# A change to a kernel

A Trainium2 kernel in raw Bass. Each change is traced through the code before it is run; then its result is given, and at the end why.

## The inputs

From the reference program:

~~~python
kernel_name = 'mk_conv_attn_hybrid_d2_conv_nchw128_r4_58730a'
~~~

The reference program's inputs, by name, type and shape:

~~~text
x: float32 [8, 32, 16, 16]
L0_conv_w_dw: float32 [16, 1, 5, 5]
L0_conv_ln_w: float32 [16]
L0_conv_w_off: float32 [3, 16]
L0_conv_wq: float32 [32, 32]
L0_conv_wk: float32 [32, 32]
L0_conv_wv: float32 [32, 32]
L0_conv_wo: float32 [32, 32]
L0_conv_rpe: float32 [4, 31, 31]
L1_ffn_gate_w: float32 [16, 32]
L1_ffn_gate_b: float32 [16]
L1_ffn_weight1: float32 [16, 33, 128]
L1_ffn_weight2: float32 [16, 129, 32]
~~~

## The kernel

This version passes the check below. Parts that the changes do not touch are left out, as marked.

~~~python
from contextlib import ExitStack
import numpy as np
import concourse.bass as bass
from concourse import mybir
F32 = mybir.dt.float32
BF16 = mybir.dt.bfloat16
U32 = mybir.dt.uint32
ALU = mybir.AluOpType
ACT = mybir.ActivationFunctionType
AX = mybir.AxisListType
P = 128
B, C = 8, 32
IMG = 16
M = IMG * IMG
NHALF = M // P
G = 2
# ... lines 17 to 19 left out
KS, STRIDE, PAD = 5, 4, 2
# ... lines 21 to 27 left out
NE, HID = 16, 128
E4 = P // C
EQ = NE // E4
TOPK = 8
NT = 2
B4 = B // NT
# ... lines 34 to 41 stand in the diff
SCORE_BOUND = float(C)
TAKEN = -3e38
SQRT_SET, LN_EXP_SET, GELU_SET = 3, 6, 10
SHUT = 2.0 ** 40
# ... lines 46 to 51 left out
CONST_COLS, NCONST = columns(
    ("same_b", B), ("eps", 1), ("bound", 1), ("head", HG), ("ref_x", 1), ("at_row", 4), ("at_pixel", 3),
    ("points", 2 * N),
    ("ident", P), ("center", P), ("avg", P),
    ("same_b4", NT * B), ("minus_b4", B4), ("row_b", B), ("row_slot", E4), ("frac_x", IMG), ("steps", MAXSHIFT),
    ("shut", P), ("center_c", P))
CONST_CUTS = (0, CONST_COLS["ident"][0], CONST_COLS["same_b4"][0], CONST_COLS["shut"][0], NCONST)
# ... lines 59 to 100 left out
def build(nc, x_in, consts_in, weights_in, w1_in, w2_in, out):
    with ExitStack() as ctx:
        def sb(name, shape, dt=F32):
            return ctx.enter_context(nc.sbuf_tensor(name, shape, dt))
        def sem(name):
            return ctx.enter_context(nc.semaphore(name))
        ps = ctx.enter_context(nc.psum_tensor("ps", [P, 8 * 512], F32))
        def bank(n, cols=512):
            return ps[:, 512 * n:512 * n + cols]
# ... lines 110 to 114 left out
        def const(name):
            lo, hi = CONST_COLS[name]
            return cst[:, lo:hi]
# ... lines 118 to 120 left out
        ident, same_b = const("ident"), const("same_b")
# ... lines 122 to 132 left out
        gate_blk = sb("gate_blk", [P, NT, NE, B])
# ... lines 134 to 155 left out
        vo = sb("vo", [P, G, NT, B4 * C])
# ... lines 157 to 179 left out
        d_prob = sb("d_prob", [P, NHALF, 32, N])
        prob_t = sb("prob_t", [P, NHALF, G, NT, P])
        x_nat = sb("x_nat", [P, NT, M])
        wo_sum = sb("wo_sum", [P, G])
# ... lines 184 to 207 stand in the diff
        g_sum = sb("g_sum", [P, 1])
        g_rec = sb("g_rec", [P, 1])
        chosen = sb("chosen", [P, M])
        top = sb("top", [P, TOPK])
        rest = sb("rest", [P, M])
        rec_row = sb("rec_row", [C, P])
        row_rec = sb("row_rec", [P, B])
        picked_t = sb("picked_t", [P, NHALF, P])
        pooled = sb("pooled", [P, EQ, E4, B])
        hidden_blk = sb("hidden_blk", [P, EQ, E4, E4, B])
        out2_blk = sb("out2_blk", [P, B, C])
        y_sb = sb("y_sb", [P, NT, M])
        xnt_ps = bank(0).rearrange("p (h g c) -> p h g c", h=NHALF, g=G)
# ... lines 221 to 243 stand in the diff
        lg_ps = ps[:, 3072:4096].rearrange("p (h g t k j) -> p h g t k j", h=NHALF, g=G, t=NT, k=HG)
        hid_ps = bank(3, P).rearrange("p (q e b) -> p q e b", q=EQ, e=E4)
        first_banks, second_banks = [(2, 3), (4, 5)], (6, 7)
        late_ps = ps[:, 1024:3072].rearrange("p (b h q) -> p b h q", b=B4, h=NHALF)
        def banks(pair, cols):
            return ps[:, 512 * pair[0]:512 * pair[0] + 1024].rearrange("p (b q) -> p b q", b=2)[:, :, 0:cols]
# ... lines 250 to 261 left out
        xn_turned, xn_tok_copied, x_nat_loaded = sem("xn_turned"), sem("xn_tok_copied"), sem("x_nat_loaded")
# ... lines 263 to 274 left out
        vo_done, vo_copied = sem("vo_done"), sem("vo_copied")
# ... lines 276 to 280 left out
        d_exp_ready, d_rec_ready = sem("d_exp_ready"), sem("d_rec_ready")
        d_prob_ready = [sem(f"d_prob_ready{h}") for h in range(NHALF)]
        prob_turned, prob_copied, att_done = sem("prob_turned"), sem("prob_copied"), sem("att_done")
        ln_c_ready, ln_sq_ready, ln_ss_ready, ln_log_ready, ln_rstd_ready = (
# ... lines 285 to 297 stand in the diff
        pooled_done, pooled_ready, hidden_done = sem("pooled_done"), sem("pooled_ready"), sem("hidden_done")
        hidden_ready = sem("hidden_ready")
        out2_done, out2_ready = sem("out2_done"), sem("out2_ready")
        y_done, y_ready = sem("y_done"), sem("y_ready")
        def conv_view(g, i):
            rows = qpad_ps[g][:, STRIDE * i:STRIDE * i + KS, :]
            return bass.AP(tensor=rows.tensor, offset=rows.offset,
                           ap=[list(rows.ap[0]), [STRIDE, NK], [PADIMG, KS], [1, KS]])
# ... lines 306 to 310 left out
        def tap(engine, product, g, window, shift, weights, x0=0):
            return engine.tensor_tensor(
                product[:, g, :, :, x0:], window[:, :, x0 + shift:IMG + shift].rearrange("p (y h) x -> p h y x", h=HG),
                weights[:, g, x0:].unsqueeze(1).unsqueeze(1).to_broadcast([P, HG, IMG, IMG - x0]), ALU.mult)
        def centred_ps(h):
            return att_ps[h].rearrange("p (b c) -> p b c", b=B)
# ... lines 317 to 327 stand in the diff
                cols = slice(CONST_CUTS[n], CONST_CUTS[n + 1])
                sp.dma_start(cst[:, cols], consts_in[:, cols]).then_inc(const_loaded[n], 16)
            sp.dma_start(x_sb[:, 0, :], x_in[0]).then_inc(x_loaded[0], 16)
            load_const(0)
# ... lines 332 to 336 left out
            for t in range(NT):
                for b in range(B4):
                    sp.dma_start(x_nat[C * b:C * b + C, t, :],
                                 x_in[:, GC * (B4 * t + b):GC * (B4 * t + b) + GC, :]).then_inc(x_nat_loaded, 16)
            sp.wait_ge(y_ready, 1)
            sp.dma_start(out[0], y_sb[:, 0, :]).then_inc(stored, 16)
            sp.wait_ge(stored, 32)
        @block.gpsimd
        def _(pool):
            steps = [0]
            def link(ins):
                steps[0] += 1
# ... lines 349 to 354 stand in the diff
            def blocks(dst, src, n_groups, width):
                return nc.gpsimd.tensor_tensor(
                    dst, src.unsqueeze(2).to_broadcast([P, n_groups, B, width]),
                    same_b.unsqueeze(1).unsqueeze(3).to_broadcast([P, n_groups, B, width]), ALU.mult)
# ... lines 359 to 363 left out
            same_b4 = const("same_b4").rearrange("p (t b) -> p t b", t=NT)
            rpe = weight("rpe").rearrange("p (g k) -> p g k", g=G)
            nc.gpsimd.tensor_tensor(
                rpe_blk[:, :, :, :], rpe.unsqueeze(2).to_broadcast([P, G, 4, HG * RPAD]),
                const("minus_b4").unsqueeze(1).unsqueeze(3).to_broadcast([P, G, 4, HG * RPAD]),
                ALU.mult).then_inc(rpe_blk_ready, 1)
            link(nc.gpsimd.tensor_scalar(wk_s[:, :, :], wkvo[:, 0], QK_SCALE, None, ALU.mult))
# ... lines 371 to 374 left out
            nc.gpsimd.tensor_copy(back_to_n[:, :].rearrange("p (r x) -> p x r", x=NK),
                                  ident.rearrange("p (x r) -> p x r", x=NK)).then_inc(back_to_n_ready, 1)
            pool.wait_ge(off_n_ready, 1)
            for g in range(G):
                blocks(woblk[:, g].unsqueeze(1), wkvo[:, 2, g].unsqueeze(1), 1, C).then_inc(wkvo_ready, 1)
            nc.gpsimd.tensor_tensor(
                gate_blk[:, :, :, :], weight("gate_w").unsqueeze(1).unsqueeze(3).to_broadcast([P, NT, NE, B]),
                same_b4.unsqueeze(2).to_broadcast([P, NT, NE, B]), ALU.mult).then_inc(gate_blk_ready, 1)
# ... lines 383 to 388 left out
            nc.gpsimd.tensor_tensor(odd[:, :], odd_over[:, :], over[:, :, 2], ALU.add).then_inc(masks_ready, 1)
# ... lines 390 to 392 left out
            link(nc.gpsimd.tensor_tensor(dist[:, :, :], frac[:, :].unsqueeze(2).to_broadcast([P, G, IMG]),
                                         const("frac_x").unsqueeze(1).to_broadcast([P, G, IMG]), ALU.subtract))
            nc.gpsimd.tensor_scalar(tap_next[:, :, :], dist[:, :, :], 0.0, None, ALU.max)
            link(nc.gpsimd.tensor_scalar(tap_prev[:, :, :], dist[:, :, :], -1.0, 0.0, ALU.mult, ALU.max))
            pool.wait_ge(hat_smp_ready, 1)
            for h in range(NHALF):
                nc.gpsimd.tensor_tensor(w_smp[:, h], hat_smp[:, h], hat_smp[:, 2], ALU.mult).then_inc(w_smp_ready, 1)
            link(nc.gpsimd.tensor_tensor(tap_both[:, :, :], tap_next[:, :, :], tap_prev[:, :, :], ALU.add))
            nc.gpsimd.tensor_scalar(tap_here[:, :, :], tap_both[:, :, :], -1.0, 1.0, ALU.mult,
                                    ALU.add).then_inc(taps_ready, 1)
# ... lines 403 to 405 left out
            tap(nc.gpsimd, right, 0, win, 1, tap_next).then_inc(part_ready[0], 1)
            tap(nc.gpsimd, here, 0, win, 0, tap_here).then_inc(part_ready[0], 1)
            pool.wait_ge(wo_c_ready, 1)
            for g in range(G):
# ... lines 410 to 436 stand in the diff
            act.dma_start(wts[:, 0:WEIGHT_CUT], weights_in[:, 0:WEIGHT_CUT]).then_inc(weights_loaded[0], 16)
            def load_table(functions):
                nc.scalar.add_instruction(mybir.InstLoadActFuncSet(
# ... lines 440 to 444 left out
            nc.scalar.activation(gn_std[:, :], meanvar[:, :, 1], ACT.Sqrt, bias=const("eps")).then_inc(gn_std_ready, 1)
            def copy_q(g):
                act.wait_ge(off_ready, g + 1)
                nc.scalar.activation(q_sb[:, g].rearrange("p (y x) -> p y x", y=IMG), q_ps[g],
                                     ACT.Copy).then_inc(q_copied, 1)
            act.wait_ge(xn_turned, 1)
            nc.scalar.activation(xn_tok[:, :, :, :], xnt_ps, ACT.Copy, scale=0.5).then_inc(xn_tok_copied, 1)
            copy_q(0)
            act.wait_ge(centered, 1)
            nc.scalar.activation(off_sq[:, :], cen_ps, ACT.Square).then_inc(squared, 1)
            act.wait_ge(var_done, 1)
            nc.scalar.activation(off_std[:, :], var_ps, ACT.Sqrt, bias=const("eps")).then_inc(off_std_ready, 1)
# ... lines 457 to 465 left out
            def distance(a, k, axis, place):
                act.wait_ge(points_ready, axis + 1)
                return nc.scalar.activation(a[:, k], points[:, axis], ACT.Abs, bias=const(place)[:, k:k + 1],
                                            scale=-1.0)
# ... lines 470 to 474 left out
            nc.scalar.activation(hat_smp[:, :, :], a_smp[:, :, :], ACT.Relu, bias=1.0, scale=-1.0).then_inc(
                hat_smp_ready, 1)
            act.wait_ge(off_done, 4)
            nc.scalar.activation(half_tanh[:, :], off_ps[2], ACT.Tanh, scale=0.5).then_inc(half_tanh_ready, 1)
            load_table(LN_EXP_SET)
            act.wait_ge(shifts_done, 1)
            nc.scalar.activation(win[:, :, :], row_ps[0][:, :, 0:IMG + 1], ACT.Copy).then_inc(win_copied, 1)
            def copy_heads(w, ready):
                for hh in range(HG):
                    nc.scalar.activation(kv[:, w, :, :, hh], kv_ps[w].rearrange("p g (t j) -> p g t j", t=NT), ACT.Copy,
                                         scale=const("head")[:, hh:hh + 1]).then_inc(ready, 1)
# ... lines 486 to 488 left out
            nc.scalar.activation(d_exp[:, 0], d_sub[:, 0], ACT.Exp).then_inc(d_exp_ready, 1)
# ... lines 490 to 492 left out
            nc.scalar.activation(d_exp[:, 1], d_sub[:, 1], ACT.Exp).then_inc(d_exp_ready, 1)
            act.wait_ge(vo_done, 1)
            nc.scalar.activation(vo_c[:, :, :, :], voc_ps, ACT.Copy).then_inc(vo_copied, 1)
            for h in range(NHALF):
                act.wait_ge(prob_turned, h + 1)
# ... lines 498 to 508 stand in the diff
                                     scale=float(C) ** -0.5).then_inc(ln_sq_ready, 1)
            def keep_centred(h):
                nc.scalar.activation(ln_c[:, h], centred_ps(h), ACT.Copy).then_inc(ln_c_ready, 1)
            square_centred(0)
# ... lines 513 to 519 stand in the diff
            keep_centred(1)
            def exponent(dst, scores):
                return nc.scalar.activation(dst, scores, ACT.Exp, bias=const("bound"))
            for h in range(NHALF):
                act.wait_ge(scores_done, h + 1)
                exponent(e_tok[:, 0:2, h], banks(first_banks[h], M)).then_inc(exp_ready, 1)
            act.wait_ge(scores_done, 3)
            exponent(e_tok[:, 2:4].rearrange("p b h q -> p b (h q)"), banks(second_banks, 512)).then_inc(exp_ready, 1)
            act.wait_ge(scores_done, 4)
# ... lines 529 to 554 stand in the diff
            nc.scalar.activation(hidden_diagonal(), hid_ps, ACT.Gelu).then_inc(hidden_ready, 1)
            act.wait_ge(y_done, 2)
            nc.scalar.activation(y_sb[:, 1, :], y_ps[1], ACT.Copy).then_inc(act_step, 1)
            act.wait_ge(act_step, 1)
            act.dma_start(out[1], y_sb[:, 1, :]).then_inc(stored, 16)
        @block.tensor
        def _(pe):
            mm = nc.tensor.matmul
            def nx_rows(nx):
                return slice(nx * P // NK, (nx + 1) * P // NK)
            def keep_busy(wait, n_bank):
                for _ in range(BUSY[wait]):
                    mm(bank(n_bank, P), zeros[:, :], zeros[:, :], start=True, stop=True)
            pe.wait_ge(zeros_set, 1)
            keep_busy("xn_ready", 7)
# ... lines 570 to 584 left out
            mm(cen_ps, const("center"), off[:, :], start=True, stop=True).then_inc(centered, 1)
            pe.wait_ge(squared, 1)
            mm(var_ps, const("avg"), off_sq[:, :], start=True, stop=True).then_inc(var_done, 1)
# ... lines 588 to 662 left out
            pe.wait_ge(x_nat_loaded, 16 * B)
# ... lines 664 to 677 left out
            keep_busy("d_prob_ready", 0)
            for h in range(NHALF):
                pe.wait_ge(d_prob_ready[h], 1)
                for g in range(G):
                    for t in range(NT):
                        first = 2 * B * g + B * t
                        last = nc.tensor.transpose(
                            pt_ps[:, h, g, t], d_prob[:, h, first:first + B].rearrange("p b n -> p (b n)"), ident)
                last.then_inc(prob_turned, 1)
            keep_busy("prob_copied", 7)
            pe.wait_ge(vo_copied, 1)
            for h in range(NHALF):
                pe.wait_ge(prob_copied, h + 1)
                for t in range(NT):
                    for g in range(G):
                        last = mm(att_ps[h][:, P * t:P * t + P], prob_t[:, h, g, t], vo_c[:, g, t],
# ... lines 694 to 705 stand in the diff
                          stop=True, skip_group_check=True)
            def score_first(h):
                for b in range(2):
                    last = score(bank(first_banks[h][b], M), b, h)
                return last
            def score_second(h):
                for b in range(2, 4):
                    last = score(bank(second_banks[b - 2])[:, M * h:M * h + M], b, h, start=(h == 0))
# ... lines 714 to 810 stand in the diff
                          pooled[:, q].rearrange("p e b -> p (e b)"), start=False, stop=True,
                          skip_group_check=True)
# ... lines 813 to 819 stand in the diff
                    last = mm(out2_ps[E4 * B * q:E4 * B * q + E4 * B],
# ... lines 821 to 832 stand in the diff
            def link(ins):
                steps[0] += 1
                ins.then_inc(dve_step, 1)
                dve.wait_ge(dve_step, steps[0])
            tt = nc.vector.tensor_tensor
            ts = nc.vector.tensor_scalar
            stt = nc.vector.scalar_tensor_tensor
            reduce = nc.vector.tensor_reduce
            nc.vector.memset(zeros[:, :], 0.0).then_inc(zeros_set, 1)
            nc.vector.memset(ps[:, 1024:2048], 0.0).then_inc(qpad_zeroed, 1)
            for g in range(G):
                dve.wait_ge(x_loaded[g], 16)
                link(nc.vector.bn_stats(stats[:, g], x_sb[:, g]))
# ... lines 846 to 849 left out
            tt(wblk[:, 0, 0],
               wq[:, 0].rearrange("p (g o) -> p g o", g=G).unsqueeze(2).to_broadcast([P, G, B, GC]),
               same_b.unsqueeze(1).unsqueeze(3).to_broadcast([P, G, B, GC]), ALU.mult).then_inc(wq_ready, 1)
            dve.wait_ge(gn_std_ready, 1)
            link(nc.vector.reciprocal(gn_rstd[:, :], gn_std[:, :]))
            for g in range(G):
                ts(xn[:, g], x_sb[:, g], meanvar[:, g, 0:1], gn_rstd[:, g:g + 1], ALU.subtract,
                   ALU.mult).then_inc(xn_ready, 1)
            dw = weight("dw").rearrange("p (a b) -> p a b", a=KS).unsqueeze(1).to_broadcast([P, NK, KS, KS])
            for g in range(G):
# ... lines 860 to 863 left out
                reduce(off[:, g * N:(g + 1) * N], taps[:, g].rearrange("p i j k -> p (i j) k"), AX.X,
                       ALU.add).then_inc(off_ready, 1)
# ... lines 866 to 871 left out
            tt(off_nblk[:, :, :, :], off_wblk[:, :, :, :], off_rstd[:, :, :].unsqueeze(2).to_broadcast([P, G, B, N]),
               ALU.mult).then_inc(off_n_ready, 1)
            dve.wait_ge(weights_loaded[1], 16)
            link(reduce(wo_sum[:, :], wkvo[:, 2], AX.X, ALU.add))
            stt(out=wo_c[:, :, :], in0=wo_sum[:, :].unsqueeze(2).to_broadcast([P, G, C]), scalar=-1.0 / C,
                in1=wkvo[:, 2], op0=ALU.mult, op1=ALU.add).then_inc(wo_c_ready, 1)
            for axis in range(2):
                dve.wait_ge(tanh_ready, axis + 1)
                stt(out=points[:, axis].rearrange("p (q n) -> p q n", n=N),
                    in0=th[:, axis].rearrange("p (q n) -> p q n", n=N), scalar=OFFSET,
                    in1=const("points")[:, axis * N:(axis + 1) * N].unsqueeze(1).to_broadcast([P, G * B, N]),
                    op0=ALU.mult, op1=ALU.add).then_inc(points_ready, 1)
            for k in range(4):
                dve.wait_ge(a_rel_ready, k + 1)
                ts(minus_hat_rel[:, k], a_rel[:, k], -1.0, 0.0, ALU.add, ALU.min).then_inc(hat_rel_ready, 1)
# ... lines 887 to 900 left out
            stt(out=xs[:, :, :].rearrange("p g n -> p (g n)"), in0=half_tanh[:, :], scalar=1.0,
                in1=xs_ps.rearrange("p g n -> p (g n)"), op0=ALU.add, op1=ALU.mult).then_inc(xs_ready, 1)
# ... lines 903 to 910 left out
            for h in range(NHALF):
                dve.wait_ge(logits_done, h + 1)
                link(reduce(d_max[:, h], lg_rows[h], AX.X, ALU.max))
                tt(d_sub[:, h], lg_rows[h], d_max[:, h].unsqueeze(2).to_broadcast([P, 32, N]),
                   ALU.subtract).then_inc(d_sub_ready, 1)
            for h in range(NHALF):
                dve.wait_ge(d_exp_ready, h + 1)
                link(reduce(d_sum[:, h], d_exp[:, h], AX.X, ALU.add))
                if h == 0:
                    nc.vector.reciprocal(d_rec[:, h], d_sum[:, h]).then_inc(d_rec_ready, 1)
                else:
                    link(nc.vector.reciprocal(d_rec[:, h], d_sum[:, h]))
                    by_denominator(nc.vector, h).then_inc(d_prob_ready[h], 1)
            def by_token(a):
                return a.unsqueeze(2).to_broadcast([P, B, C])
# ... lines 926 to 932 stand in the diff
                tt(t1[:, h], centred_ps(h) if h else ln_c[:, h], by_token(ln_rstd[:, 0, h]),
# ... lines 934 to 964 stand in the diff
                tt(g_tok[:, h], raw_ps[:, h], ln_rstd[:, 1, h].unsqueeze(1).to_broadcast([P, NE, B]),
                   ALU.mult).then_inc(g_tok_ready, 1)
            dve.wait_ge(g_done, 1)
            link(nc.vector.max(top[:, :], g_ps[0]))
            ts(g_low[:, :], top[:, 0:1], -1.0, None, ALU.mult).then_inc(g_low_ready, 1)
            nc.vector.match_replace(rest[:, :], top[:, :], g_ps[0], TAKEN).then_inc(g_low_ready, 1)
            dve.wait_ge(g_low_ready, 2)
            dve.wait_ge(g_exp_ready, 1)
            for h in range(NHALF):
                tokens = slice(P * h, P * h + P)
                stt(out=chosen[:, tokens], in0=rest[:, tokens], scalar=0.5 * TAKEN, in1=g_exp[:, tokens],
                    op0=ALU.is_le, op1=ALU.mult).then_inc(chosen_ready, 1)
                if h == 0:
# ... lines 978 to 989 stand in the diff
                tt(pooled[C * e:C * e + C, :, e, :],
# ... lines 991 to 1003 stand in the diff
    from concourse.bass_utils import run_bass_kernel_spmd
    x_rows = np.ascontiguousarray(np.asarray(x).reshape(B, G, GC, M).transpose(1, 0, 2, 3).reshape(G, P, M))
    w = np.zeros((P, NWEIGHT), np.float32)
# ... lines 1007 to 1038 left out
~~~

## The check

Each version is built for the chip and then run in the instruction-level simulator with its race detector on. The run must end, and the outputs must be finite and agree with the reference within bounds. A version can fail by a data race, a semaphore race, a deadlock, NaN or inf, wrong values, a read of memory that it has not written, or a refusal by the build. The simulator fills memory that was never written with NaN and refuses most reads of bytes that still belong to an earlier tile.

## Change 1, to the kernel above

~~~diff
--- before.py
+++ after.py
@@ -34,8 +34,8 @@
 EPS = 1e-5
 BUSY = {
     "xn_ready": 45, "off_ready": 22, "off_blk_ready": 28, "w_smp_ready": 20, "xs_ready": 8,
-    "d_prob_ready": 0, "prob_copied": 3, "t1_ready": 20, "t1_copied": 7, "g_tok_ready": 8,
-    "chosen_ready": 14, "hidden_ready": 3, "out2_ready": 2,
+    "d_prob_ready": 0, "prob_copied": 3, "t1_ready": 2, "t1_second": 3, "g_low_ready": 8,
+    "chosen_ready": 8, "pooled_ready": 10, "hidden_ready": 3, "out2_ready": 4,
 }
 QK_SCALE = float(DH) ** -0.5
 OFFSET = 1.0 / NK * 0.5 * (IMG - 1)
@@ -184,24 +184,27 @@
         wo_c = sb("wo_c", [P, G, C])
         woblk_c = sb("woblk_c", [P, G, B, C])
         vo_c = sb("vo_c", [P, G, NT, B4 * C])
-        x2 = sb("x2", [P, NHALF, B, C])
         ln_c = sb("ln_c", [P, NHALF, B, C])
         u = sb("u", [P, NHALF, B, C])
         ln_sq = sb("ln_sq", [P, NHALF, B, C + 1])
-        ln_ss = sb("ln_ss", [P, 2, NHALF, B])
+        ln_ss = sb("ln_ss", [P, NHALF, B])
         ln_log = sb("ln_log", [P, 2, NHALF, B])
         ln_rstd = sb("ln_rstd", [P, 2, NHALF, B])
-        c_scaled = sb("c_scaled", [P, NHALF, B, C])
-        u_sq = sb("u_sq", [P, NHALF, B, C + 1])
+        ones = sb("ones", [P, C])
+        c_t = sb("c_t", [P, NT, M])
+        x_less_c = sb("x_less_c", [P, NT, M])
+        mean_t = sb("mean_t", [P, NT, M])
+        sum_c = sb("sum_c", [P, NT, M])
+        u_sq = sb("u_sq", [P, NT, M])
+        sum_sq = sb("sum_sq", [P, NT, M])
+        sum_log = sb("sum_log", [P, NT, M])
+        sum_rec = sb("sum_rec", [P, NT, M])
+        o_t = sb("o_t", [P, NT, M])
+        res_t = sb("res_t", [P, NT, M])
         t1 = sb("t1", [P, NHALF, B, C])
         t1_t = sb("t1_t", [P, NT, M])
         e_tok = sb("e_tok", [P, B, NHALF, M])
-        e_sum = sb("e_sum", [P, B, NHALF])
-        e_fold = sb("e_fold", [P, 2, 2, M // 2])
-        e_rec = sb("e_rec", [P, B, NHALF])
         ut = sb("ut", [P, NT, M])
-        o_n = sb("o_n", [P, NHALF, B, C])
-        t2 = sb("t2", [P, NHALF, B, C])
         g_tok = sb("g_tok", [P, NHALF, NE, B])
         g_low = sb("g_low", [P, 1])
         g_exp = sb("g_exp", [P, M])
@@ -221,23 +224,27 @@
         off_ps = [bank(n, G * B * N) for n in (0, 1, 4)]
         row_ps = [ps[:, 1024 * g:1024 * g + 1024].rearrange("p (r c) -> p r c", c=RPAD) for g in range(G)]
         pt_ps = ps[:, 0:1024].rearrange("p (h g t m) -> p h g t m", h=NHALF, g=G, t=NT)
-        t1t_ps = [bank(h, NT * P).rearrange("p (t m) -> p t m", t=NT) for h in range(NHALF)]
-        ot_ps = [bank(t, M) for t in range(NT)]
-        y_ps = [bank(t, M) for t in range(NT)]
+        t1t_ps = [bank(6 + h, NT * P).rearrange("p (t m) -> p t m", t=NT) for h in range(NHALF)]
+        conv_ps = bank(0).rearrange("p (t m) -> p t m", t=NT)
+        ct_ps = bank(1).rearrange("p (t m) -> p t m", t=NT)
+        sum_ps = [bank(n, M) for n in (1, 7)]
+        ot_ps = [bank(n, M) for n in (6, 0)]
+        ss_ps = ps[:, 5 * 512 + M:5 * 512 + M + NHALF * B].rearrange("p (h b) -> p h b", h=NHALF)
+        y_ps = [bank(n, M) for n in (1, 5)]
         qpad_ps = [bank(2 + g, PADIMG * PADIMG).rearrange("p (y x) -> p y x", y=PADIMG) for g in range(G)]
         q_ps = [qpad_ps[g][:, PAD:PAD + IMG, PAD:PAD + IMG] for g in range(G)]
         att_ps = [bank(2 + h, B * C) for h in range(NHALF)]
-        raw_ps = bank(6, NHALF * P).rearrange("p (h e b) -> p h e b", h=NHALF, e=NE)
-        g_ps = [bank(n, M) for n in (3, 7)]
+        raw_ps = bank(5, NHALF * P).rearrange("p (h e b) -> p h e b", h=NHALF, e=NE)
+        g_ps = [bank(n, M) for n in (3, 2)]
         xs_ps = bank(4, G * P).rearrange("p (g n) -> p g n", g=G)
         kv_ps = [bank(n, G * P).rearrange("p (g n) -> p g n", g=G) for n in (5, 4)]
         vo_ps = bank(5).rearrange("p (g t j) -> p g t j", g=G, t=NT)
         voc_ps = bank(4).rearrange("p (g t j) -> p g t j", g=G, t=NT)
-        u_ps = [bank(4 + t, NHALF * P).rearrange("p (h b c) -> p h b c", h=NHALF, b=B4) for t in range(NT)]
-        pickt_ps = [bank(n, P) for n in (4, 5)]
-        recrow_ps = bank(6, P)[0:C]
+        u_ps = bank(4).rearrange("p (t h b c) -> p t h b c", t=NT, h=NHALF, b=B4)
+        pickt_ps = [bank(n, P) for n in (4, 7)]
+        recrow_ps = bank(2, P)[0:C]
         out2_ps = bank(7, C)
-        pool_ps = bank(2, P)[0:C]
+        pool_ps = ps[0:C, 4 * 512 + M:4 * 512 + M + P]
         cen_ps = bank(6, G * N)
         var_ps = bank(7, G * N)
         tx_ps = ps[:, 7 * 512 + 64:7 * 512 + 64 + G]
@@ -285,13 +292,15 @@
             sem("ln_c_ready"), sem("ln_sq_ready"), sem("ln_ss_ready"), sem("ln_log_ready"), sem("ln_rstd_ready"))
         t1_ready, t1_turned = sem("t1_ready"), sem("t1_turned")
         t1_copied = [sem(f"t1_copied{h}") for h in range(NHALF)]
-        folded_ready = sem("folded_ready")
-        scores_done, exp_ready, e_sum_ready = sem("scores_done"), sem("exp_ready"), sem("e_sum_ready")
-        e_rec_ready = sem("e_rec_ready")
-        ut_done, ut_copied, u_turned, x2_ready = sem("ut_done"), sem("ut_copied"), sem("u_turned"), sem("x2_ready")
-        u_copied, raw_done, g_tok_ready, u_sum_ready = sem("u_copied"), sem("raw_done"), sem("g_tok_ready"), sem("u_sum_ready")
-        t2_ready, g_done = sem("t2_ready"), sem("g_done")
-        c_scaled_ready = [sem(f"c_scaled_ready{t}") for t in range(NT)]
+        ones_set, c_turned, c_copied = sem("ones_set"), sem("c_turned"), sem("c_copied")
+        conv_done, x_less_c_ready, mean_ready = sem("conv_done"), sem("x_less_c_ready"), sem("mean_ready")
+        scores_done, exp_ready = sem("scores_done"), sem("exp_ready")
+        sums_done, sum_c_ready, ot_done, ut_ready = sem("sums_done"), sem("sum_c_ready"), sem("ot_done"), sem("ut_ready")
+        sum_sq_ready, u_sq_ready, ss_done = sem("sum_sq_ready"), sem("u_sq_ready"), sem("ss_done")
+        sum_log_ready, sum_rec_ready = sem("sum_log_ready"), sem("sum_rec_ready")
+        o_t_ready, res_ready = sem("o_t_ready"), sem("res_ready")
+        u_turned, u_copied, raw_done, g_tok_ready = sem("u_turned"), sem("u_copied"), sem("raw_done"), sem("g_tok_ready")
+        g_done = sem("g_done")
         g_low_ready, g_exp_ready = sem("g_low_ready"), sem("g_exp_ready")
         chosen_ready, picked_turned, picked_copied = sem("chosen_ready"), sem("picked_turned"), sem("picked_copied")
         g_rec_ready, rec_spread = sem("g_rec_ready"), sem("rec_spread")
@@ -317,11 +326,6 @@
         def by_denominator(engine, h):
             return engine.tensor_tensor(d_prob[:, h], d_exp[:, h], d_rec[:, h].unsqueeze(2).to_broadcast([P, 32, N]),
                                         ALU.mult)
-        def scale_by_sum(engine, t):
-            batches = slice(B4 * t, B4 * t + B4)
-            return engine.tensor_tensor(
-                c_scaled[:, :, batches], ln_c[:, :, batches],
-                e_sum[:, batches].rearrange("p b h -> p h b").unsqueeze(3).to_broadcast([P, NHALF, B4, C]), ALU.mult)
         @block.sync
         def _(sp):
             def load_const(n):
@@ -349,6 +353,7 @@
                 ins.then_inc(pool_step, 1)
                 pool.wait_ge(pool_step, steps[0])
             nc.gpsimd.memset(ln_sq[:, :, :, C:C + 1], EPS).then_inc(eps_set, 1)
+            nc.gpsimd.memset(ones[:, :], 1.0).then_inc(ones_set, 1)
             nc.gpsimd.memset(left[:, :, :, :, 0:1], 0.0).then_inc(left_edge_zeroed, 1)
             nc.gpsimd.memset(pooled[:, :, :, :], 0.0).then_inc(pooled_zeroed, 1)
             nc.gpsimd.memset(hidden_blk[:, :, :, :, :], 0.0).then_inc(hidden_zeroed, 1)
@@ -410,27 +415,10 @@
                 blocks(woblk_c[:, g].unsqueeze(1), wo_c[:, g].unsqueeze(1), 1, C).then_inc(wkvo_ready, 1)
             pool.wait_ge(d_rec_ready, 1)
             by_denominator(nc.gpsimd, 0).then_inc(d_prob_ready[0], 1)
-            def fold(n, e):
-                return nc.gpsimd.tensor_tensor(e_fold[:, n], e[:, :, 0:M // 2], e[:, :, M // 2:], ALU.add)
-            pool.wait_ge(exp_ready, 3)
-            fold(0, e_tok[:, 3]).then_inc(folded_ready, 1)
-            pool.wait_ge(exp_ready, 4)
-            fold(1, e_tok[:, 6:8, 0]).then_inc(folded_ready, 1)
-            pool.wait_ge(ln_c_ready, NHALF)
-            pool.wait_ge(e_sum_ready, NHALF + 2)
-            scale_by_sum(nc.gpsimd, 0).then_inc(c_scaled_ready[0], 1)
-            pool.wait_ge(u_copied, NT)
-            pool.wait_ge(ln_rstd_ready, NHALF + 1)
-            for h in range(NHALF):
-                nc.gpsimd.tensor_tensor(t2[:, h], u[:, h], ln_rstd[:, 1, h].unsqueeze(2).to_broadcast([P, B, C]),
-                                        ALU.mult).then_inc(t2_ready, 1)
-            pool.wait_ge(e_rec_ready, 1)
-            for h in range(NHALF):
-                last = nc.gpsimd.tensor_tensor(
-                    o_n[:, h], u[:, h], e_rec[:, :, h].unsqueeze(2).to_broadcast([P, B, C]), ALU.mult)
-            link(last)
-            for h in range(NHALF):
-                nc.gpsimd.tensor_tensor(x2[:, h], o_n[:, h], ln_c[:, h], ALU.subtract).then_inc(x2_ready, 1)
+            pool.wait_ge(x_nat_loaded, 16 * B)
+            pool.wait_ge(c_copied, NT)
+            nc.gpsimd.tensor_tensor(x_less_c[:, :, :], x_nat[:, :, :], c_t[:, :, :], ALU.subtract).then_inc(
+                x_less_c_ready, 1)
         @block.scalar
         def _(act):
             act.dma_start(x_sb[:, 1, :], x_in[1]).then_inc(x_loaded[1], 16)
@@ -498,11 +486,11 @@
                 nc.scalar.activation(prob_t[:, h], pt_ps[:, h], ACT.Copy).then_inc(prob_copied, 1)
             act.wait_ge(vo_done, 2)
             nc.scalar.activation(vo[:, :, :, :], vo_ps, ACT.Copy).then_inc(vo_copied, 1)
-            def inverse_root(k, h):
-                act.wait_ge(ln_ss_ready, NHALF * k + h + 1)
-                nc.scalar.activation(ln_log[:, k, h], ln_ss[:, k, h], ACT.Ln).then_inc(ln_log_ready, 1)
-                act.wait_ge(ln_log_ready, NHALF * k + h + 1)
-                nc.scalar.activation(ln_rstd[:, k, h], ln_log[:, k, h], ACT.Exp, scale=-0.5).then_inc(ln_rstd_ready, 1)
+            def inverse_root(h):
+                act.wait_ge(ln_ss_ready, h + 1)
+                nc.scalar.activation(ln_log[:, 0, h], ln_ss[:, h], ACT.Ln).then_inc(ln_log_ready, 1)
+                act.wait_ge(ln_log_ready, h + 1)
+                nc.scalar.activation(ln_rstd[:, 0, h], ln_log[:, 0, h], ACT.Exp, scale=-0.5).then_inc(ln_rstd_ready, 1)
             def square_centred(h):
                 act.wait_ge(att_done, h + 1)
                 nc.scalar.activation(ln_sq[:, h, :, 0:C], centred_ps(h), ACT.Square,
@@ -513,7 +501,7 @@
             keep_centred(0)
             square_centred(1)
             for h in range(NHALF):
-                inverse_root(0, h)
+                inverse_root(h)
             act.wait_ge(t1_turned, 1)
             nc.scalar.activation(t1_t[:, :, 0:P], t1t_ps[0], ACT.Copy).then_inc(t1_copied[0], 1)
             act.wait_ge(t1_ready, NHALF)
@@ -529,26 +517,33 @@
             for h in range(NHALF):
                 exponent(e_tok[:, B4:, h], late_ps[:, :, h]).then_inc(exp_ready, 1)
             def square_sums(t):
-                batches = slice(B4 * t, B4 * t + B4)
-                act.wait_ge(u_turned, t + 1)
-                nc.scalar.activation(u_sq[:, :, batches, 0:C], u_ps[t], ACT.Square,
-                                     scale=float(C) ** -0.5).then_inc(ln_sq_ready, 1)
-            for t in range(NT):
-                act.wait_ge(ut_done, t + 1)
-                nc.scalar.activation(ut[:, t], ot_ps[t], ACT.Copy).then_inc(ut_copied, 1)
-                if t == 0:
-                    square_sums(0)
+                act.wait_ge(sums_done, t + 1)
+                nc.scalar.activation(sum_sq[:, t], sum_ps[t], ACT.Square, scale=EPS ** 0.5).then_inc(sum_sq_ready, 1)
+            def square_u(t):
+                act.wait_ge(ut_ready, t + 1)
+                nc.scalar.activation(u_sq[:, t], ut[:, t], ACT.Square).then_inc(u_sq_ready, 1)
+            def log_sums(t):
+                act.wait_ge(sums_done, t + 1)
+                nc.scalar.activation(sum_log[:, t], sum_ps[t], ACT.Ln).then_inc(sum_log_ready, 1)
+            square_sums(0)
+            square_u(0)
             square_sums(1)
-            act.wait_ge(ln_ss_ready, NHALF + NT)
-            nc.scalar.activation(ln_log[:, 1], ln_ss[:, 1], ACT.Ln).then_inc(ln_log_ready, 1)
+            log_sums(0)
+            square_u(1)
+            act.wait_ge(ss_done, 1)
+            nc.scalar.activation(ln_log[:, 1], ss_ps, ACT.Ln, scale=-1.0 / C).then_inc(ln_log_ready, 1)
             act.wait_ge(ln_log_ready, NHALF + 1)
             nc.scalar.activation(ln_rstd[:, 1], ln_log[:, 1], ACT.Exp, scale=-0.5).then_inc(ln_rstd_ready, 1)
-            for t in range(NT):
-                nc.scalar.activation(u[:, :, B4 * t:B4 * t + B4], u_ps[t], ACT.Copy).then_inc(u_copied, 1)
+            act.wait_ge(u_turned, 1)
+            nc.scalar.activation(u[:, :, :, :].rearrange("p h (t b) c -> p t h b c", t=NT), u_ps, ACT.Copy).then_inc(
+                u_copied, 1)
+            log_sums(1)
             act.wait_ge(g_done, 2)
             act.wait_ge(g_low_ready, 1)
             nc.scalar.activation(g_exp[:, :], g_ps[1], ACT.Exp, bias=g_low[:, 0:1],
                                  accum_out=g_sum[:, 0:1]).then_inc(g_exp_ready, 1)
+            act.wait_ge(sum_log_ready, NT)
+            nc.scalar.activation(sum_rec[:, :, :], sum_log[:, :, :], ACT.Exp, scale=-1.0).then_inc(sum_rec_ready, 1)
             load_table(GELU_SET)
             act.wait_ge(hidden_zeroed, 1)
             act.wait_ge(hidden_done, 1)
@@ -694,12 +689,31 @@
                                   start=False, stop=(g == G - 1), skip_group_check=True)
                 last.then_inc(att_done, 1)
             t1_rows = t1[:, :, :, :].rearrange("p h b c -> p h (b c)")
-            keep_busy("t1_ready", 6)
-            for h in range(NHALF):
+            c_rows = ln_c[:, :, :, :].rearrange("p h b c -> p h (b c)")
+            def convolve(t, g):
+                return mm(conv_ps[:, t].rearrange("p (h m) -> p h m", h=NHALF), vo[:, g, t], prob_t[:, :, g, t],
+                          start=(t == 0 and g == 0), stop=(g == G - 1), skip_group_check=True)
+            def turn_c(h):
+                pe.wait_ge(ln_c_ready, h + 1)
+                for t in range(NT):
+                    last = mm(ct_ps[:, t, h * P:(h + 1) * P], c_rows[:, h, P * t:P * t + P], ident,
+                              start=(h == 0 and t == 0), stop=True, is_transpose=True, skip_group_check=True)
+                return last
+            def turn_t1(h):
                 pe.wait_ge(t1_ready, h + 1)
                 for t in range(NT):
                     last = nc.tensor.transpose(t1t_ps[h][:, t], t1_rows[:, h, P * t:P * t + P], ident)
                 last.then_inc(t1_turned, 1)
+            pe.wait_ge(vo_copied, 2)
+            for g in range(G):
+                convolve(0, g)
+            turn_c(0)
+            keep_busy("t1_ready", 5)
+            turn_t1(0)
+            keep_busy("t1_second", 5)
+            turn_t1(1)
+            convolve(1, 0)
+            turn_c(1).then_inc(c_turned, 1)
             def score(scores, b, h, start=True):
                 rows = slice(C * (b % B4), C * (b % B4) + C)
                 return mm(scores, t1_t[rows, b // B4, h * P:(h + 1) * P], t1_t[rows, b // B4, :], start=start,
@@ -714,97 +728,111 @@
                 return last
             def attend(b, h):
                 rows = slice(C * (b % B4), C * (b % B4) + C)
-                return mm(ot_ps[b // B4][rows], t1[:, h, b], e_tok[:, b, h], start=(h == 0), stop=False,
+                return mm(ot_ps[b // B4][rows], t1[:, h, b], e_tok[:, b, h], start=(h == 0), stop=(h == NHALF - 1),
                           skip_group_check=True)
-            def add_residual(t):
-                rows = c_scaled[:, :, B4 * t:B4 * t + B4].rearrange("p h b c -> p h (b c)")
-                pe.wait_ge(c_scaled_ready[t], 1)
+            def add_up(b, h):
+                rows = slice(C * (b % B4), C * (b % B4) + C)
+                return mm(sum_ps[b // B4][rows], ones[:, :], e_tok[:, b, h], start=(h == 0), stop=(h == NHALF - 1),
+                          skip_group_check=True)
+            def sum_squares(squares, t, start=False):
                 for h in range(NHALF):
-                    last = mm(ot_ps[t][:, h * P:(h + 1) * P], rows[:, h], ident, start=False, stop=(h == NHALF - 1),
-                              is_transpose=True, skip_group_check=True)
-                last.then_inc(ut_done, 1)
+                    last = mm(ss_ps[:, h, B4 * t:B4 * t + B4], squares[:, t, h * P:(h + 1) * P], const("minus_b4"),
+                              start=(start and h == 0), stop=True, skip_group_check=True)
+                return last
             def turn_back(t):
-                pe.wait_ge(ut_copied, t + 1)
                 for h in range(NHALF):
-                    last = nc.tensor.transpose(bank(4 + t)[:, h * P:(h + 1) * P], ut[:, t, h * P:(h + 1) * P], ident)
-                last.then_inc(u_turned, 1)
+                    last = mm(bank(4)[:, M * t + h * P:M * t + (h + 1) * P], ut[:, t, h * P:(h + 1) * P], ident,
+                              start=(t == 0 and h == 0), stop=True, is_transpose=True, skip_group_check=True)
+                return last
             def raw_logits(t):
                 for h in range(NHALF):
                     last = mm(raw_ps[:, h].rearrange("p e b -> p (e b)"), ut[:, t, h * P:(h + 1) * P],
-                              gate_blk[:, t].rearrange("p e b -> p (e b)"), start=(t == 0 and h == 0),
+                              gate_blk[:, t].rearrange("p e b -> p (e b)"), start=False,
                               stop=(t == NT - 1), skip_group_check=True)
                 return last
-            keep_busy("t1_copied", 6)
-            pe.wait_ge(ln_c_ready, NHALF)
-            pe.wait_ge(vo_copied, 2)
             for h in range(NHALF):
                 pe.wait_ge(t1_copied[h], 1)
             score_first(0).then_inc(scores_done, 1)
             score_second(0)
             score_first(1).then_inc(scores_done, 1)
             score_second(1).then_inc(scores_done, 1)
+            convolve(1, 1).then_inc(conv_done, 1)
+            pe.wait_ge(ones_set, 1)
+            pe.wait_ge(c_copied, NT)
+            pe.wait_ge(exp_ready, 1)
+            for b in range(2):
+                add_up(b, 0)
             pe.wait_ge(exp_ready, NHALF)
             for h in range(NHALF):
                 for b in range(B4, B):
                     last = score(late_ps[:, b - B4, h], b, h, start=(h == 0))
             last.then_inc(scores_done, 1)
+            for b in range(2):
+                add_up(b, 1)
             pe.wait_ge(exp_ready, NHALF + 1)
             for h in range(NHALF):
+                for b in range(2, B4):
+                    last = add_up(b, h)
+            last.then_inc(sums_done, 1)
+            for h in range(NHALF):
                 for b in range(B4):
-                    attend(b, h)
+                    last = attend(b, h)
+            last.then_inc(ot_done, 1)
+            pe.wait_ge(mean_ready, 1)
             for h in range(NHALF):
                 pe.wait_ge(exp_ready, NHALF + 1 + h + 1)
                 for b in range(B4, B):
-                    attend(b, h)
-            add_residual(0)
-            turn_back(0)
-            add_residual(1)
+                    last = add_up(b, h)
+                if h == NHALF - 1:
+                    last.then_inc(sums_done, 1)
+                for b in range(B4, B):
+                    last = attend(b, h)
+            last.then_inc(ot_done, 1)
+            pe.wait_ge(sum_sq_ready, 1)
+            sum_squares(sum_sq, 0, start=True)
+            pe.wait_ge(u_sq_ready, 1)
+            sum_squares(u_sq, 0)
+            pe.wait_ge(sum_sq_ready, NT)
+            sum_squares(sum_sq, 1)
             pe.wait_ge(gate_blk_ready, 1)
             raw_logits(0)
-            turn_back(1)
+            pe.wait_ge(ut_ready, NT)
             raw_logits(1).then_inc(raw_done, 1)
-            for n in range(2):
+            pe.wait_ge(u_sq_ready, NT)
+            sum_squares(u_sq, 1).then_inc(ss_done, 1)
+            def bias(n):
                 mm(g_ps[n], ident, weight("gate_b").to_broadcast([P, M]), start=True, stop=False, skip_group_check=True)
-            def add_values(t):
-                for g in range(G):
-                    mm(y_ps[t].rearrange("p (h m) -> p h m", h=NHALF), vo[:, g, t], prob_t[:, :, g, t],
-                       start=(g == 0), stop=False, skip_group_check=True)
-            keep_busy("g_tok_ready", 2)
-            for h in range(NHALF):
+            def turn_logits(n, h):
                 pe.wait_ge(g_tok_ready, h + 1)
-                last = mm(g_ps[0][:, h * P:(h + 1) * P], g_tok[:, h].rearrange("p e b -> p (e b)"), ident, start=False,
+                return mm(g_ps[n][:, h * P:(h + 1) * P], g_tok[:, h].rearrange("p e b -> p (e b)"), ident, start=False,
                           stop=(h == NHALF - 1), is_transpose=True, skip_group_check=True)
-            last.then_inc(g_done, 1)
-            for h in range(NHALF):
-                last = mm(g_ps[1][:, h * P:(h + 1) * P], g_tok[:, h].rearrange("p e b -> p (e b)"), ident, start=False,
-                          stop=(h == NHALF - 1), is_transpose=True, skip_group_check=True)
-            last.then_inc(g_done, 1)
-            for t in range(NT):
-                add_values(t)
+            bias(0)
+            turn_back(0)
+            turn_back(1).then_inc(u_turned, 1)
+            turn_logits(0, 0)
+            turn_logits(0, 1).then_inc(g_done, 1)
+            bias(1)
+            turn_logits(1, 0)
+            turn_logits(1, 1).then_inc(g_done, 1)
+            keep_busy("g_low_ready", 5)
             pe.wait_ge(g_low_ready, 2)
             mm(hid_ps.rearrange("p q e b -> p (q e) b"), ident, weight("bias1").unsqueeze(2).to_broadcast([P, NE, B]),
                start=True, stop=False, skip_group_check=True)
-            keep_busy("chosen_ready", 2)
+            keep_busy("chosen_ready", 5)
             for h in range(NHALF):
                 pe.wait_ge(chosen_ready, h + 1)
                 nc.tensor.transpose(pickt_ps[h], chosen[:, h * P:(h + 1) * P], ident).then_inc(picked_turned, 1)
             pe.wait_ge(g_rec_ready, 1)
             mm(recrow_ps, g_rec[:, 0:1].to_broadcast([P, C]), ident, start=True, stop=True).then_inc(rec_spread, 1)
             for h in range(NHALF):
-                pe.wait_ge(t2_ready, h + 1)
+                pe.wait_ge(u_copied, 1)
                 pe.wait_ge(picked_copied, h + 1)
                 for b in range(B):
-                    last = mm(pool_ps[:, NE * b:NE * b + NE], t2[:, h, b, :], picked_t[:, h, b::B],
+                    last = mm(pool_ps[:, NE * b:NE * b + NE], u[:, h, b, :], picked_t[:, h, b::B],
                               start=(h == 0 and b == 0), stop=(h == NHALF - 1), skip_group_check=True)
             last.then_inc(pooled_done, 1)
-            x2_rows = x2[:, :, :, :].rearrange("p h b c -> p h (b c)")
-            pe.wait_ge(x2_ready, NHALF)
-            for t in range(NT):
-                for h in range(NHALF):
-                    mm(y_ps[t][:, h * P:(h + 1) * P], x2_rows[:, h, P * t:P * t + P], ident,
-                       start=False, stop=False, is_transpose=True, skip_group_check=True)
             pe.wait_ge(w1_loaded, 16)
-            mm(y_ps[0], ident, x_nat[:, 0], start=False, stop=False, skip_group_check=True)
+            keep_busy("pooled_ready", 5)
             pe.wait_ge(pooled_ready, E4)
             for q in range(EQ):
                 last = mm(hid_ps[:, q].rearrange("p e b -> p (e b)"), w1_sb[:, q, :],
@@ -813,7 +841,7 @@
             last.then_inc(hidden_done, 1)
             mm(out2_ps, ident, weight("bias2"), start=True, stop=False, skip_group_check=True)
             pe.wait_ge(w2_loaded, 16)
-            keep_busy("hidden_ready", 4)
+            keep_busy("hidden_ready", 5)
             pe.wait_ge(hidden_ready, 1)
             for e in range(E4):
                 for q in range(EQ):
@@ -821,12 +849,13 @@
                               hidden_blk[:, q, e].rearrange("p f b -> p (f b)"), w2_sb[:, E4 * q + e],
                               start=False, stop=(e == E4 - 1), skip_group_check=True)
             last.then_inc(out2_done, 1)
-            mm(y_ps[1], ident, x_nat[:, 1], start=False, stop=False, skip_group_check=True)
+            pe.wait_ge(res_ready, 1)
+            mm(y_ps[1], ident, res_t[:, 1], start=True, stop=False, skip_group_check=True)
             keep_busy("out2_ready", 6)
             for t in range(NT):
                 pe.wait_ge(out2_ready, t + 1)
                 mm(y_ps[t], out2_blk[:, B4 * t:B4 * t + B4].rearrange("p b o -> p (b o)"), chosen[:, :],
-                   start=False, stop=True, skip_group_check=True).then_inc(y_done, 1)
+                   start=(t == 0), stop=True, skip_group_check=True).then_inc(y_done, 1)
         @block.vector
         def _(dve):
             steps = [0]
@@ -926,7 +955,7 @@
             dve.wait_ge(eps_set, 1)
             for h in range(NHALF):
                 dve.wait_ge(ln_sq_ready, h + 1)
-                reduce(ln_ss[:, 0, h], ln_sq[:, h], AX.X, ALU.add).then_inc(ln_ss_ready, 1)
+                reduce(ln_ss[:, h], ln_sq[:, h], AX.X, ALU.add).then_inc(ln_ss_ready, 1)
             dve.wait_ge(ln_c_ready, 1)
             for h in range(NHALF):
                 dve.wait_ge(ln_rstd_ready, h + 1)
@@ -934,31 +963,19 @@
                    ALU.mult).then_inc(t1_ready, 1)
             dve.wait_ge(t1_turned, 2)
             nc.vector.tensor_copy(t1_t[:, :, P:], t1t_ps[1]).then_inc(t1_copied[1], 1)
-            for h in range(NHALF):
-                dve.wait_ge(exp_ready, h + 1)
-                reduce(e_sum[:, 0:2, h], e_tok[:, 0:2, h], AX.X, ALU.add).then_inc(e_sum_ready, 1)
-            def add_up(sums, e):
-                return reduce(sums, e, AX.X, ALU.add)
-            dve.wait_ge(exp_ready, 3)
-            add_up(e_sum[:, 2], e_tok[:, 2])
-            dve.wait_ge(folded_ready, 1)
-            add_up(e_sum[:, 3], e_fold[:, 0]).then_inc(e_sum_ready, 2)
-            dve.wait_ge(exp_ready, 4)
-            add_up(e_sum[:, 4:6, 0], e_tok[:, 4:6, 0])
-            dve.wait_ge(folded_ready, 2)
-            add_up(e_sum[:, 6:8, 0], e_fold[:, 1]).then_inc(e_sum_ready, 1)
-            dve.wait_ge(exp_ready, 5)
-            add_up(e_sum[:, B4:, 1], e_tok[:, B4:, 1]).then_inc(e_sum_ready, 1)
-            dve.wait_ge(e_sum_ready, NHALF + 4)
-            sums = e_sum[:, :, :].rearrange("p b h -> p h b")
-            scale_by_sum(nc.vector, 1).then_inc(c_scaled_ready[1], 1)
-            stt(out=u_sq[:, :, :, C], in0=sums, scalar=EPS, in1=sums, op0=ALU.mult, op1=ALU.mult).then_inc(u_sum_ready, 1)
-            dve.wait_ge(u_sum_ready, 1)
+            dve.wait_ge(c_turned, 1)
             for t in range(NT):
-                batches = slice(B4 * t, B4 * t + B4)
-                dve.wait_ge(ln_sq_ready, NHALF + t + 1)
-                reduce(ln_ss[:, 1, :, batches], u_sq[:, :, batches], AX.X, ALU.add).then_inc(ln_ss_ready, 1)
-            nc.vector.reciprocal(e_rec[:, :, :], e_sum[:, :, :]).then_inc(e_rec_ready, 1)
+                nc.vector.tensor_copy(c_t[:, t], ct_ps[:, t]).then_inc(c_copied, 1)
+            dve.wait_ge(conv_done, 1)
+            dve.wait_ge(x_less_c_ready, 1)
+            tt(mean_t[:, :, :], conv_ps, x_less_c[:, :, :], ALU.add).then_inc(mean_ready, 1)
+            for t in range(NT):
+                dve.wait_ge(c_copied, t + 1)
+                dve.wait_ge(sums_done, t + 1)
+                tt(sum_c[:, t], sum_ps[t], c_t[:, t], ALU.mult).then_inc(sum_c_ready, 1)
+                dve.wait_ge(sum_c_ready, t + 1)
+                dve.wait_ge(ot_done, t + 1)
+                tt(ut[:, t], ot_ps[t], sum_c[:, t], ALU.add).then_inc(ut_ready, 1)
             dve.wait_ge(raw_done, 1)
             dve.wait_ge(ln_rstd_ready, NHALF + 1)
             for h in range(NHALF):
@@ -978,12 +995,17 @@
                     nc.vector.reciprocal(g_rec[:, :], g_sum[:, :]).then_inc(g_rec_ready, 1)
             for h in range(NHALF):
                 dve.wait_ge(picked_turned, h + 1)
-                nc.vector.tensor_copy(picked_t[:, h], pickt_ps[h]).then_inc(picked_copied, 1)
+                tt(picked_t[:, h].rearrange("p (e b) -> p e b", b=B), pickt_ps[h].rearrange("p (e b) -> p e b", b=B),
+                   ln_rstd[:, 1, h].unsqueeze(1).to_broadcast([P, NE, B]), ALU.mult).then_inc(picked_copied, 1)
             dve.wait_ge(g_rec_ready, 1)
             dve.wait_ge(const_loaded[2], 16)
             ts(row_rec[:, :], const("row_b"), g_rec[:, 0:1], None, ALU.mult)
             dve.wait_ge(rec_spread, 1)
             link(nc.vector.tensor_copy(rec_row[:, :], recrow_ps))
+            def divide(t):
+                dve.wait_ge(sum_rec_ready, 1)
+                return tt(o_t[:, t], ot_ps[t], sum_rec[:, t], ALU.mult).then_inc(o_t_ready, 1)
+            divide(0)
             dve.wait_ge(pooled_zeroed, 1)
             dve.wait_ge(pooled_done, 1)
             for e in range(E4):
@@ -991,13 +1013,19 @@
                    pool_ps.rearrange("p (b q e) -> p e q b", q=EQ, e=E4)[:, e],
                    rec_row[:, :].rearrange("p (q e b) -> p e q b", q=EQ, e=E4)[:, e],
                    ALU.mult).then_inc(pooled_ready, 1)
+            divide(1)
+            dve.wait_ge(mean_ready, 1)
+            for n, t in enumerate((1, 0)):
+                dve.wait_ge(o_t_ready, NT if t else 1)
+                tt(res_t[:, t], o_t[:, t], mean_t[:, t], ALU.add).then_inc(res_ready, 1)
             dve.wait_ge(out2_done, 1)
             for t in range(NT):
                 batches = slice(B4 * t, B4 * t + B4)
                 tt(out2_blk[:, batches], out2_ps.unsqueeze(1).to_broadcast([P, B4, C]),
                    row_rec[:, batches].unsqueeze(2).to_broadcast([P, B4, C]), ALU.mult).then_inc(out2_ready, 1)
             dve.wait_ge(y_done, 1)
-            nc.vector.tensor_copy(y_sb[:, 0, :], y_ps[0]).then_inc(y_ready, 1)
+            dve.wait_ge(res_ready, NT)
+            tt(y_sb[:, 0, :], y_ps[0], res_t[:, 0], ALU.add).then_inc(y_ready, 1)
 def kernel(x, L0_conv_w_dw, L0_conv_ln_w, L0_conv_w_off, L0_conv_wq, L0_conv_wk, L0_conv_wv, L0_conv_wo, L0_conv_rpe,
            L1_ffn_gate_w, L1_ffn_gate_b, L1_ffn_weight1, L1_ffn_weight2):
     import concourse.bacc as bacc
~~~

### Trace

1. Hunks in order.
- BUSY counts: new keys `t1_second`, `g_low_ready`, `pooled_ready`.
- SBUF: drops `x2`, `c_scaled`, `e_sum`, `e_fold`, `e_rec`, `o_n`, `t2`. Adds `ones`, `c_t`, `x_less_c`, `mean_t`, `sum_c`, `sum_sq`, `sum_log`, `sum_rec`, `o_t`, `res_t`.
- PSUM: `t1t_ps` 6/7, `conv_ps` 0, `ct_ps` 1, `sum_ps` 1/7, `ot_ps` 6/0, `ss_ps` and `raw_ps` in 5, `y_ps` 1/5, `g_ps` 3/2, `u_ps` 4, `pickt_ps` 4/7, `recrow_ps` 2, `pool_ps` in 4.
- Semaphores: replaced to match. `scale_by_sum` goes.
- Pool: memset of `ones`; the folds, `t2`, `o_n` and `x2` become one subtract into `x_less_c`.
- ACT: squares and logs of sums, `u` copy, `sum_rec`.
- PE: convolution earlier, `turn_c`, `add_up`, `sum_squares`, new tail.
- DVE: `c_t`, `mean_t`, `sum_c`, `ut`, `divide`, `res_t`, final add.

2. Does early PE work overwrite live banks? `convolve(0, g)` writes bank 0 and `turn_c(0)` bank 1, both former `pt_ps`. The attention loop has already waited `prob_copied` up to 2. `keep_busy("t1_ready", 5)` writes bank 5, formerly `vo_ps`, after `pe.wait_ge(vo_copied, 2)`. These close.

3. Accumulation bits in banks 0 and 1. `convolve(0,0)` starts and clears the bank; (0,1) adds to columns 0-255; (1,0) finds clear bits in 256-511 and overwrites; (1,1) adds. `turn_c` starts once at h=0,t=0, and its four blocks use disjoint 128-column ranges. The Trainium skill's PSUM page states that a matmul without the first flag overwrites where the bit is clear, so these values stand.

4. Can the early turns deadlock? PE needs `ln_c_ready` 1, then `t1_ready` 1 and 2, then `ln_c_ready` 2. ACT makes the second `ln_c` after `t1_turned` 1 and `t1_ready` 2, both available before PE's wait for `ln_c_ready` 2. No cycle. The removed score-side wait on `ln_c_ready` is covered by `turn_c(1)`, so bank 3 is not overwritten under `keep_centred(1)`.

5. Scores and sums. `score_second` enters banks 6/7 after both `t1_copied` waits. `late_ps` (banks 2-5) waits `exp_ready` 2. `add_up(0,0)` writes bank 1 rows 0-31 after `c_copied` 2; b=3 uses rows 96-127, so each start clears its own quadrant. Bank 7 sums and bank 6 attends follow `exp_ready` 3. Bank 0 attends follow `mean_ready` 1, which follows DVE's read of `conv_ps`. `ones` is ordered by `ones_set`. Closed.

6. Is `x_less_c` ordered? Pool waits `x_nat_loaded` for 8×16=128 and `c_copied` 2. DVE waits `x_less_c_ready` before `mean_t`. Its PSUM operand is on DVE, not Pool. Legal and ordered.

7. Variance. `sum_sq` is EPS·sum² on each of 32 channel rows; `minus_b4` contracts 32 rows with a minus sign, consistent with its use for the negated hats. Log scale −1/C gives mean u² + EPS·sum², the old quantity. In bank 5 only `sum_squares(sum_sq, 0, start=True)` at h=0 starts; raw logits use columns 0-255 and `ss_ps` 256-271, so first writes overwrite and later ones add. `minus_b4` is loaded by then: `mean_ready` follows Pool, which read the same constant earlier.

8. Who reads bank 1 after `sums_done` 1? ACT runs `sum_sq[:, t], sum_ps[t]` and DVE runs `tt(sum_c[:, t], sum_ps[t], c_t[:, t], ALU.mult)`; both wait for `sums_done`. Bank 7 repeats this at 2. Nothing printed orders the two reads. The Trainium skill's PSUM page says ACT and DVE reads of one bank and quadrant at once collide on the chip. Other code avoids this: `copy_q` waits `off_ready`, and the gate logits go into two banks. No bytes are changed by either read, so it is a byte race in no sense; whether the detector counts it is not settled by the printed code. This stays open as a possible bank conflict.

9. Tail banks. `bias(0)` and `bias(1)` take banks 3 and 2 after the late exponents. `turn_back` fills bank 4; ACT copies it before `g_exp`, which precedes `chosen`, so `pickt_ps[0]` and `pool_ps` follow. `log_sums(1)` also precedes `g_exp`, freeing bank 7. `keep_busy("out2_ready", 6)` is behind `res_ready` 1, whose t=1 add waits `o_t_ready` 2, so both `divide` reads of banks 6 and 0 are finished. Bank 5 as `y_ps[1]` follows `g_tok`. Closed.

10. Algebra of the residual, old side. `ot_ps` held attend + c·sum, because `add_residual` transposed `c_scaled` into it. Then `o_n` = attend/sum + c, `x2` = `o_n` − c = attend/sum, and y = values + attend/sum + x + FFN, with values from `add_values` on `vo`.

11. New side. `conv_ps` is the same `vo` product. `x_less_c` is x − c, so `mean_t` = values + x − c. Is c restored? `tt(ut[:, t], ot_ps[t], sum_c[:, t], ALU.add)` puts attend + c·sum into SBUF `ut`; `ot_ps` itself is unchanged, since `add_residual` is gone and `attend` stops at h=1. Then `tt(o_t[:, t], ot_ps[t], sum_rec[:, t], ALU.mult)` gives attend/sum without c. `res_t` = attend/sum + values + x − c.

12. Does a later line add c? `y_ps[1]` receives `res_t[:, 1]` plus the FFN term; `y_sb[:, 0]` is `y_ps[0]` plus `res_t[:, 0]`. `c_t` is read only by `x_less_c` and `sum_c`, and `sum_c` only by `ut`. `ut` goes to squares, raw logits and `u`, hence to the gate and pooling, not the direct residual. Both halves of the output therefore lack c.

13. `sum_rec` is Exp(−Ln sum) over both halves, after `sum_log_ready` 2; sums of exponentials are positive, so no NaN is indicated. Row and column meanings of `sum_ps` match `ot_ps`.

14. Weighing: the missing c holds on every schedule and leaves finite results, subject only to its size against the bound, which is not printed. The unordered paired bank reads of step 8 would be met earlier if counted as a conflict, but that is uncertain. The forecast is wrong values, with a bank conflict as the alternative.

Verdict before the run: it gives wrong values (chance of passing: 12 in 100).

### Result

The version failed with a data race.

~~~text
PsumBankConflict: PSUM bank conflict (core 0): Activation READ(ps) and the earlier DVE READ(ps) both use PSUM bank 1, partitions 0-31, and nothing orders them: the earlier instruction is DVE instruction #60 and engine Activation is only synchronized with DVE instructions through #58.
Prior Instruction I-878 : DVE TensorTensor wait:S[sums_done]>=1 out=[dt.float32@sum_c_set:[[512, 128], [1, 256]]] in=[dt.float32@ps_set+512:[[4096, 128], [1, 256]], dt.float32@c_t_set:[[512, 128], [1, 256]]] op=AluOpType.mult  update:S[sum_c_ready]++1
Current Instruction I-228 : ACT Activation wait:S[sums_done]>=1 out=[dt.float32@sum_sq_set:[[512, 128], [1, 256]]] in=[dt.float32@ps_set+512:[[4096, 128], [1, 256]], 0, 0.0031622776601683794, 0] func=ActivationFunctionType.Square  update:S[sum_sq_ready]++1
~~~

## Trying a fix

Step 8 found it: DVE's `sum_c` multiply (I-878, #60) and ACT's `sum_sq` Square (I-228) both read bank 1, ordered only through #58. ACT must wait for `sum_c_ready`, in `log_sums` too, covering bank 7. Steps 11 and 12 name `divide`'s missing c; it should read `ut`.

~~~diff
--- before.py
+++ after.py
@@ -518,5 +518,5 @@
                 exponent(e_tok[:, B4:, h], late_ps[:, :, h]).then_inc(exp_ready, 1)
             def square_sums(t):
-                act.wait_ge(sums_done, t + 1)
+                act.wait_ge(sum_c_ready, t + 1)
                 nc.scalar.activation(sum_sq[:, t], sum_ps[t], ACT.Square, scale=EPS ** 0.5).then_inc(sum_sq_ready, 1)
             def square_u(t):
@@ -524,5 +524,5 @@
                 nc.scalar.activation(u_sq[:, t], ut[:, t], ACT.Square).then_inc(u_sq_ready, 1)
             def log_sums(t):
-                act.wait_ge(sums_done, t + 1)
+                act.wait_ge(sum_c_ready, t + 1)
                 nc.scalar.activation(sum_log[:, t], sum_ps[t], ACT.Ln).then_inc(sum_log_ready, 1)
             square_sums(0)
@@ -1005,5 +1005,5 @@
             def divide(t):
                 dve.wait_ge(sum_rec_ready, 1)
-                return tt(o_t[:, t], ot_ps[t], sum_rec[:, t], ALU.mult).then_inc(o_t_ready, 1)
+                return tt(o_t[:, t], ut[:, t], sum_rec[:, t], ALU.mult).then_inc(o_t_ready, 1)
             divide(0)
             dve.wait_ge(pooled_zeroed, 1)
~~~

Each ACT read of `sum_ps[t]` now follows DVE's read. DVE reaches count 2 through `ot_done` 1 and `sums_done` 2, which PE gives before waiting for `sum_sq_ready`, so no cycle forms. `ut` times `sum_rec` restores c, and `sum_rec_ready` follows ACT's wait for `ut_ready` 2, ordering the SBUF read. The remaining risk is another bank pair or a slip in left-out lines. Chance of passing: 86 in 100.

The patched version passed the check.

The patched version passed (it was not run on a chip), so waiting for `sum_c_ready` cures the conflict. "In `log_sums` too" is more than the cure needs: `log_sums(0)` and `log_sums(1)` each follow a `square_u` that waits for `ut_ready`, raised after the multiply. The `ut` hunk was not run alone, so whether the missing c alone would exceed the bounds is not shown.

## Why change 1 failed

The deciding rule, shown by the message, is that two engines in one PSUM bank and the same 32-partition quadrant must be ordered, even when both only read. Before the change DVE summed `e_tok` and `e_fold` in SBUF, so the two engines shared no bank of sums. On a chip the two reads could give wrong results wherever they overlap in time: the Trainium skill's PSUM page measures a ScalarE read overlapping a VectorE read as `PSUM_COLLISION`, with mostly wrong data.

The trace in hindsight. Step 8 found the pair and rightly said that neither read changes bytes, but left open whether the check counts it, and step 14 ranked it below wrong values as "uncertain". The check does count it. Nothing printed orders the two reads, and they come long before any output is compared, so the conflict should have led the forecast.

Steps 10 to 12 hold as arithmetic: `x_less_c` removes c, while `ot_ps` no longer contains c·sum. The patched version multiplies `ut`, which does contain it, by `sum_rec`. Whether the failing version's values would exceed the bound was not run, since the conflict stopped it first.

To carry over. When a change gives two engines a read of the same PSUM bank and quadrant, and both wait only on the producer, check for a wait that orders the readers, directly or through other instructions; an unordered pair of reads counts as a conflict.
